# A change to a kernel

A Trainium2 kernel in Tile for eight cores. Each change is traced through the code before it is run; then its result is given, and at the end why.

## The inputs

From the reference program:

~~~python
kernel_name = 'mk_decoder_postln_d1_seqx_r4_7a6ce6'
~~~

The reference program's inputs, by name, type and shape, before any split over the cores:

~~~text
x: bfloat16 [4, 512, 256]
ctx_1024: bfloat16 [4, 512, 256]
L0_attn_Wq: bfloat16 [256, 256]
L0_attn_bq: bfloat16 [256]
L0_attn_Wk: bfloat16 [256, 256]
L0_attn_bk: bfloat16 [256]
L0_attn_Wv: bfloat16 [256, 256]
L0_attn_bv: bfloat16 [256]
L0_attn_Wo: bfloat16 [256, 256]
L0_attn_bo: bfloat16 [256]
L0_xattn_Wq: bfloat16 [256, 256]
L0_xattn_bq: bfloat16 [256]
L0_xattn_Wk: bfloat16 [256, 256]
L0_xattn_bk: bfloat16 [256]
L0_xattn_Wv: bfloat16 [256, 256]
L0_xattn_bv: bfloat16 [256]
L0_xattn_Wo: bfloat16 [256, 256]
L0_xattn_bo: bfloat16 [256]
L0_ffn_gate_w: bfloat16 [256, 8]
L0_ffn_gate_b: bfloat16 [8]
L0_ffn_w1: bfloat16 [8, 256, 1024]
L0_ffn_b1: bfloat16 [8, 1024]
L0_ffn_w2: bfloat16 [8, 1024, 256]
L0_ffn_b2: bfloat16 [8, 256]
L0_ffn_ws1: bfloat16 [256, 1024]
L0_ffn_bs1: bfloat16 [1024]
L0_ffn_ws2: bfloat16 [1024, 256]
L0_ffn_bs2: bfloat16 [256]
~~~

## The kernel

This version passes the check below.

~~~python
import ml_dtypes
import numpy as np
from contextlib import ExitStack
import concourse.bass as bass
from concourse import mybir
F32 = mybir.dt.float32
BF = mybir.dt.bfloat16
U32 = mybir.dt.uint32
AF = mybir.ActivationFunctionType
ALU = mybir.AluOpType
AX = mybir.AxisListType
PE = mybir.EngineType.PE
ACT = mybir.EngineType.Activation
NEG = -1e30
def input_shard_spec():
    return {
        "x": (("core_a", "core_b"), None, None),
        "ctx_1024": (("core_a", "core_b"), None, None),
    }
def _const_ident():
    return np.eye(128, dtype=np.float32).astype(ml_dtypes.bfloat16)
def _const_bf():
    k = np.arange(128)[:, None]
    q = np.arange(128)[None, :]
    utri = (k <= q).astype(np.float32)
    ones = np.ones((128, 128), np.float32)
    iota = np.tile(np.arange(1, 129, dtype=np.float32)[None, :], (128, 1))
    iota8 = np.tile(np.arange(8, dtype=np.float32)[None, :], (128, 1))
    return np.concatenate([utri, ones, iota, iota8], axis=1).astype(ml_dtypes.bfloat16)
def _const_mask():
    m = np.zeros((2, 128, 4, 256), np.float32)
    p = np.arange(128)
    for h in range(2):
        for t in range(2):
            qpos = ((3 - t) if h else t) * 128 + p
            for kb in range(4):
                kpos = kb * 128 + p
                m[h, :, kb, t * 128:(t + 1) * 128] = np.where(kpos[:, None] > qpos[None, :], NEG, 0.0)
    return m.reshape(2, 128, 1024).astype(ml_dtypes.bfloat16)
def _const_f32():
    p = np.arange(128)
    even = ((p // 16) % 2 == 0).astype(np.float32)
    return np.stack([even, 1.0 - even, np.full(128, 1e-5, np.float32), np.zeros(128, np.float32)], axis=1)
def kernel(tc, ins, outs):
    nc = tc.nc
    out = outs[0]
    V, S, T, G, P = nc.vector, nc.scalar, nc.tensor, nc.gpsimd, nc.sync
    id_d = nc.inline_tensor(_const_ident(), name="cident")
    cb_d = nc.inline_tensor(_const_bf(), name="cbf")
    cm_d = nc.inline_tensor(_const_mask(), name="cmask")
    cf_d = nc.inline_tensor(_const_f32(), name="cf32")
    with ExitStack() as es:
        sb = es.enter_context(tc.sbuf_pool(name="sb", bufs=1))
        wk = es.enter_context(tc.sbuf_pool(name="wk", bufs=2))
        es.enter_context(tc.manual_schedule(engines={PE, ACT}))
        pools = ExitStack()
        cur = {}
        def phase(name, n_big, n_sm):
            pools.close()
            cur["p"] = pools.enter_context(tc.psum_pool(name=name, bufs=1, reuse_waits="tile"))
            cur["n"] = (n_big, n_sm)
        def sm(name, dt=F32):
            return cur["p"].tile([128, 512 if dt is F32 else 1024], dt, name=name, tag="sm", bufs=cur["n"][1])
        def big(name):
            return cur["p"].tile([128, 2, 512], F32, name=name, tag="big", bufs=cur["n"][0])
        phase("psA", 0, 8)
        x = ins["x"]
        ctx = ins["ctx_1024"]
        def wview(key):
            return ins[key].rearrange("(c p) n -> p c n", p=128)
        def wtile(nm):
            return sb.tile([128, 2, 256], BF, name=nm)
        xs = sb.tile([128, 4, 256], BF, name="xs")
        P.dma_start(out=xs[:], in_=x[0, :, :].rearrange("(t p) n -> p t n", p=128))
        ident = sb.tile([128, 128], BF, name="ident")
        S.dma_start(out=ident[:], in_=id_d[:, :])
        wk1, wq1, wv1, wo1 = wtile("wk1"), wtile("wq1"), wtile("wv1"), wtile("wo1")
        S.dma_start(out=wk1[:], in_=wview("L0_attn_Wk"))
        S.dma_start(out=wq1[:], in_=wview("L0_attn_Wq"))
        S.preload_act_table_set("natural_log_exp_and_others")
        brow1 = sb.tile([6, 128], BF, name="brow1")
        for i, key in enumerate(("L0_attn_bk", "L0_attn_bq", "L0_attn_bv")):
            G.dma_start(out=brow1[2 * i:2 * i + 2, :], in_=ins[key].rearrange("(a b) -> a b", b=128))
        h_t = T.partition_id() % 2
        h_g = G.partition_id() % 2
        mask = sb.tile([128, 4, 256], BF, name="mask")
        G.dma_start(out=mask[:], in_=cm_d[bass.ds(h_g, 1), :, :].rearrange("a p (k n) -> (a p) k n", k=4))
        P.dma_start(out=wv1[:], in_=wview("L0_attn_Wv"))
        P.dma_start(out=wo1[:], in_=wview("L0_attn_Wo"))
        cb = sb.tile([128, 392], BF, name="cb")
        P.dma_start(out=cb[:], in_=cb_d[:, :])
        utri = cb[:, 0:128]
        ones = cb[:, 128:256]
        iota = cb[:, 256:384]
        iota8 = cb[:, 384:392]
        orow = sb.tile([1, 4 * 256 + 8], BF, name="orow")
        rows = ("L0_attn_bo", "L0_xattn_bv", "L0_xattn_bo", "L0_ffn_bs2")
        def orow_load(i):
            G.dma_start(out=orow[:, i * 256:(i + 1) * 256], in_=ins[rows[i]].rearrange("(a b) -> a b", a=1))
        orow_load(0)
        xo = sb.tile([128, 2, 256], BF, name="xo")
        for t in range(2):
            G.dma_start(out=xo[:, t, :], in_=x[0, bass.ds(h_g * ((3 - 2 * t) * 128) + t * 128, 128), :])
        cs = sb.tile([128, 4, 256], BF, name="cs")
        P.dma_start(out=cs[:], in_=ctx[0, :, :].rearrange("(t p) n -> p t n", p=128))
        xw = sb.tile([128, 4, 2, 256], BF, name="xw")
        for i, key in enumerate(("L0_xattn_Wk", "L0_xattn_Wv", "L0_xattn_Wq", "L0_xattn_Wo")):
            P.dma_start(out=xw[:, i], in_=wview(key))
        brow2 = sb.tile([76, 128], BF, name="brow2")
        cf = sb.tile([128, 4], F32, name="cf")
        G.dma_start(out=cf[:], in_=cf_d[:, :])
        r = 0
        brofs = {}
        for key, n in (("L0_xattn_bq", 2), ("L0_xattn_bk", 2), ("L0_ffn_bs1", 8)):
            G.dma_start(out=brow2[r:r + n, :], in_=ins[key].rearrange("(a b) -> a b", b=128))
            brofs[key] = r
            r += n
        G.dma_start(out=brow2[r:r + 64, :], in_=ins["L0_ffn_b1"].rearrange("e (a b) -> (e a) b", b=128))
        brofs["L0_ffn_b1"] = r
        nb2 = r + 64
        for i in range(1, 4):
            orow_load(i)
        G.dma_start(out=orow[:, 1024:1032], in_=ins["L0_ffn_gate_b"].rearrange("(a b) -> a b", a=1))
        gw = sb.tile([128, 2, 8], BF, name="gw")
        P.dma_start(out=gw[:], in_=wview("L0_ffn_gate_w"))
        b2 = sb.tile([8, 256], BF, name="b2")
        P.dma_start(out=b2[:], in_=ins["L0_ffn_b2"][:, :])
        ws1 = sb.tile([128, 2, 1024], BF, name="ws1")
        P.dma_start(out=ws1[:], in_=wview("L0_ffn_ws1"))
        ws2 = sb.tile([128, 8, 256], BF, name="ws2")
        P.dma_start(out=ws2[:], in_=ins["L0_ffn_ws2"].rearrange("(m p) n -> p m n", p=128))
        w1 = []
        w2 = []
        for e2 in range(4):
            a = sb.tile([128, 2, 2, 1024], BF, name=f"w1_{e2}")
            P.dma_start(out=a[:], in_=ins["L0_ffn_w1"][2 * e2:2 * e2 + 2].rearrange("e (c p) n -> p e c n", p=128))
            b = sb.tile([128, 2, 8, 256], BF, name=f"w2_{e2}")
            P.dma_start(out=b[:], in_=ins["L0_ffn_w2"][2 * e2:2 * e2 + 2].rearrange("e (m p) n -> p e m n", p=128))
            w1 += [a[:, 0], a[:, 1]]
            w2 += [b[:, 0], b[:, 1]]
        zz = sb.tile([128, 512], BF, name="zz")
        V.memset(zz[:], 0.0)
        def warm(n, w=512):
            pz = sm("pz")
            for _ in range(n):
                T.matmul(pz[:, 0:w], lhsT=zz[:, 0:128], rhs=zz[:, 0:w], start=True, stop=True, skip_group_check=True)
        warm(6)
        xT = sb.tile([128, 2, 512], BF, name="xT")
        for c in range(2):
            pt = sm("pt_x", BF)
            for t in range(4):
                T.transpose(pt[:, t * 128:(t + 1) * 128], xs[:, t, c * 128:(c + 1) * 128], ident[:])
            (S.copy if c else V.tensor_copy)(out=xT[:, c, :], in_=pt[:, 0:512])
        bcol1 = sb.tile([128, 6], F32, name="bcol1")
        pt = sm("pt_b1", BF)
        T.transpose(pt[:, 0:6], brow1[:, :], ident[0:6, 0:6])
        V.tensor_copy(out=bcol1[:], in_=pt[:, 0:6])
        KT = sb.tile([128, 2, 512], BF, name="KT")
        QT = sb.tile([128, 2, 256], BF, name="QT")
        VT = sb.tile([128, 2, 512], BF, name="VT")
        def proj512(w, dst, b0):
            for m in range(2):
                pk = sm("pk")
                for c in range(2):
                    T.matmul(pk[:], lhsT=w[:, c, m * 128:(m + 1) * 128], rhs=xT[:, c, :], start=c == 0, stop=c == 1)
                if m == 0:
                    V.tensor_scalar(out=dst[:, 0, :], in0=pk[:], scalar1=bcol1[:, b0:b0 + 1], scalar2=None, op0=ALU.add)
                else:
                    S.activation(out=dst[:, 1, :], in_=pk[:], func=AF.Identity, bias=bcol1[:, b0 + 1:b0 + 2])
        def blk(t):
            return h_t * ((3 - 2 * t) * 128) + t * 128
        proj512(wk1, KT, 0)
        for m in range(2):
            pq = sm("pq")
            for t in range(2):
                for c in range(2):
                    T.matmul(pq[:, t * 128:(t + 1) * 128], lhsT=wq1[:, c, m * 128:(m + 1) * 128],
                             rhs=xT[:, c, bass.ds(blk(t), 128)], start=c == 0, stop=c == 1)
            if m == 0:
                V.tensor_scalar(out=QT[:, 0, :], in0=pq[:, 0:256], scalar1=bcol1[:, 2:3], scalar2=None, op0=ALU.add)
            else:
                S.activation(out=QT[:, 1, :], in_=pq[:, 0:256], func=AF.Identity, bias=bcol1[:, 3:4])
        PT = sb.tile([128, 4, 256], BF, name="PT")
        for kb in range(4):
            if kb % 2 == 0:
                sc = sm("sc")
            o = sc[:, (kb % 2) * 256:(kb % 2) * 256 + 256]
            for m in range(2):
                T.matmul(o, lhsT=KT[:, m, kb * 128:(kb + 1) * 128], rhs=QT[:, m, :], start=m == 0, stop=False)
            T.matmul(o, lhsT=ident[:], rhs=mask[:, kb, :], start=False, stop=True)
            if kb % 2:
                S.activation(out=PT[:, kb - 1:kb + 1, :].rearrange("p k n -> p (k n)"), in_=sc[:], func=AF.Exp,
                             scale=1.0 / 16)
        proj512(wv1, VT, 4)
        VE = sb.tile([128, 4, 257], BF, name="VE")
        G.memset(VE[:, :, 256:257], 1.0)
        for t in range(4):
            if t % 2 == 0:
                pv = sm("pv2")
            o = pv[:, (t % 2) * 256:(t % 2) * 256 + 256]
            for m in range(2):
                T.matmul(o, lhsT=VT[:, m, t * 128:(t + 1) * 128], rhs=wo1[:, m, :], start=m == 0, stop=False)
            T.matmul(o, lhsT=ones[0:1, :], rhs=orow[:, 0:256], start=False, stop=True)
            if t % 2:
                (S.copy if t == 3 else V.tensor_copy)(out=VE[:, t - 1:t + 1, 0:256],
                                                      in_=pv[:].rearrange("p (t n) -> p t n", t=2))
        def ln_stats(xin, pfx):
            st = wk.tile([128, 6], F32, name="st", tag=f"st{pfx}")
            V.bn_stats(out=st[:], in_=xin)
            mv = wk.tile([128, 2], F32, name="mv", tag=f"mv{pfx}")
            V.bn_aggr(out=mv[:], in_=st[:])
            ln = wk.tile([128, 1], F32, name="ln", tag=f"ln{pfx}")
            S.activation(out=ln[:], in_=mv[:, 1:2], func=AF.Ln, bias=cf[:, 2:3])
            rs = wk.tile([128, 1], F32, name="rs", tag=f"rs{pfx}")
            S.activation(out=rs[:], in_=ln[:], func=AF.Exp, scale=-0.5)
            return mv, rs
        def ln_apply(eng, o, xin, mv, rs):
            eng.tensor_scalar(out=o, in0=xin, scalar1=mv[:, 0:1], scalar2=rs[:], op0=ALU.subtract, op1=ALU.mult)
        x1f = sb.tile([128, 2, 256], F32, name="x1f")
        x1b = sb.tile([128, 2, 256], BF, name="x1b")
        lself = sb.tile([128, 2], F32, name="lself")
        def self_pv(q):
            po = sm("po")
            for k in range(4):
                T.matmul(po[:, 0:257], lhsT=PT[:, k, q * 128:(q + 1) * 128], rhs=VE[:, k, :], start=k == 0, stop=k == 3)
            ri = wk.tile([128, 1], F32, name="ri")
            V.reciprocal(out=ri[:], in_=po[:, 256:257])
            xp = wk.tile([128, 256], F32, name="xp")
            V.scalar_tensor_tensor(out=xp[:], in0=po[:, 0:256], scalar=ri[:], in1=xo[:, q, :], op0=ALU.mult, op1=ALU.add)
            mv, rs = ln_stats(xp[:], "a")
            ln_apply(V, x1b[:, q, :], xp[:], mv, rs)
            ln_apply(G, x1f[:, q, :], xp[:], mv, rs)
        cT = sb.tile([128, 2, 384], BF, name="cT")
        xwT = sb.tile([128, 4, 2, 256], BF, name="xwT")
        K2 = [sb.tile([128, 2, 384], BF, name=f"K2_{par}") for par in range(2)]
        V2 = sb.tile([128, 3, 16, 17], BF, name="V2")
        bcol = sb.tile([128, nb2], F32, name="bcol")
        G.memset(V2[:, :, :, 16:17], 1.0)
        def bc(key, i):
            o = brofs[key] + i
            return bcol[:, o:o + 1]
        def xw_transpose(i):
            pt = sm("pt_w", BF)
            for ec in range(2):
                for fc in range(2):
                    o = ec * 256 + fc * 128
                    T.transpose(pt[:, o:o + 128], xw[:, i, fc, ec * 128:(ec + 1) * 128], ident[:])
            (V.tensor_copy if i % 2 else S.copy)(out=xwT[:, i].rearrange("p c n -> p (c n)"), in_=pt[:, 0:512])
        for c in range(2):
            pt = sm("pt_c", BF)
            for t in range(3):
                T.transpose(pt[:, t * 128:(t + 1) * 128],
                            cs[:].rearrange("p t n -> p (t n)")[:, bass.ds(2 * blk(t) + c * 128, 128)], ident[:])
            (S.copy if c else V.tensor_copy)(out=cT[:, c, :], in_=pt[:, 0:384])
        xw_transpose(0)
        xw_transpose(1)
        self_pv(0)
        self_pv(1)
        pt = sm("pt_b", BF)
        T.transpose(pt[:, 0:nb2], brow2[:, :], ident[0:nb2, 0:nb2])
        V.tensor_copy(out=bcol[:], in_=pt[:, 0:nb2])
        for m in range(2):
            pk = sm("pk2")
            for c in range(2):
                T.matmul(pk[:, 0:384], lhsT=xwT[:, 0, c, m * 128:(m + 1) * 128], rhs=cT[:, c, :], start=c == 0, stop=c == 1)
            for par in range(2):
                V.tensor_scalar(out=K2[par][:, m, :], in0=pk[:, 0:384], scalar1=bc("L0_xattn_bk", m),
                                scalar2=cf[:, par:par + 1], op0=ALU.add, op1=ALU.mult)
        xw_transpose(2)
        for t in range(3):
            if t % 2 == 0:
                pv = sm("pv3")
            o = pv[:, (t % 2) * 256:(t % 2) * 256 + 256]
            for c in range(2):
                T.matmul(o, lhsT=cT[:, c, t * 128:(t + 1) * 128], rhs=xwT[:, 1, c, :], start=c == 0, stop=False)
            T.matmul(o, lhsT=ones[0:1, :], rhs=orow[:, 256:512], start=False, stop=True)
            if t == 1:
                S.copy(out=V2[:, 0:2, :, 0:16], in_=pv[:].rearrange("p (t h d) -> p t h d", d=16, t=2))
        S.copy(out=V2[:, 2, :, 0:16], in_=pv[:, 0:256].rearrange("p (h d) -> p h d", d=16))
        def transpose256(src, name):
            dst = sb.tile([128, 2, 256], BF, name=name)
            for t in range(2):
                pt = sm("pt_" + name, BF)
                for c in range(2):
                    T.transpose(pt[:, c * 128:(c + 1) * 128], src[:, t, c * 128:(c + 1) * 128], ident[:])
                V.tensor_copy(out=dst[:, :, t * 128:(t + 1) * 128], in_=pt[:, 0:256].rearrange("p (c n) -> p c n", c=2))
            return dst
        x1T = transpose256(x1b, "x1T")
        Q2 = sb.tile([128, 2, 256], BF, name="Q2")
        for m in range(2):
            pq = sm("pq2")
            for c in range(2):
                T.matmul(pq[:, 0:256], lhsT=xwT[:, 2, c, m * 128:(m + 1) * 128], rhs=x1T[:, c, :], start=c == 0, stop=c == 1)
            if m == 0:
                V.tensor_scalar(out=Q2[:, m, :], in0=pq[:, 0:256], scalar1=bc("L0_xattn_bq", m), scalar2=None, op0=ALU.add)
            else:
                S.activation(out=Q2[:, m, :], in_=pq[:, 0:256], func=AF.Identity, bias=bc("L0_xattn_bq", m))
        xw_transpose(3)
        phase("psB", 2, 4)
        units = []
        for c in range(2):
            units += [("own", c, par, gp) for par in range(2) for gp in range(2)] + [("nbr", c, 0, gp) for gp in range(2)]
        pps = {}
        AC = {}
        def scores(u):
            kind, c, par, gp = units[u]
            s2 = big("sc2")
            if kind == "own":
                for gi in range(2):
                    g = gp * 2 + gi
                    rows = slice(32 * g, 32 * g + 32)
                    for kb in range(2):
                        T.matmul(s2[:, gi, kb * 256:(kb + 1) * 256], lhsT=K2[par][rows, c, kb * 128:(kb + 1) * 128],
                                 rhs=Q2[rows, c, :], start=True, stop=True, tile_position=(32 * g, 0))
                pp = wk.tile([128, 2, 2, 256], BF, name="pp", tag="pp", bufs=4)
                S.activation(out=pp[:].rearrange("p a b n -> p a (b n)"), in_=s2[:], func=AF.Exp, scale=0.25)
            else:
                for gi in range(2):
                    g = gp * 2 + gi
                    rows = slice(32 * g, 32 * g + 32)
                    for pa in range(2):
                        T.matmul(s2[:, gi, pa * 128:(pa + 1) * 128], lhsT=K2[pa][rows, c, 256:384],
                                 rhs=Q2[rows, c, 128:256], start=True, stop=True, tile_position=(32 * g, 0))
                pp = wk.tile([128, 2, 2, 128], BF, name="pn", tag="pn", bufs=3)
                S.activation(out=pp[:].rearrange("p a b n -> p a (b n)"), in_=s2[:, :, 0:256], func=AF.Exp, scale=0.25)
            pps[u] = pp
        def pv_unit(u):
            kind, c, par, gp = units[u]
            pp = pps[u]
            if (c, 0) not in AC:
                for q in range(2):
                    AC[c, q] = [sm("AC")[:, 0:272].rearrange("p (a h d) -> p a h d", a=2, h=8), True]
            def mm(q, a, hh, lhsT, kb, last):
                t = AC[c, q]
                T.matmul(t[0][:, a, hh, :], lhsT=lhsT, rhs=V2[:, kb, c * 8 + hh, :], start=t[1], stop=last, skip_group_check=True)
                t[1] = False
            if kind == "own":
                for q in range(2):
                    for gi in range(2):
                        hh = (gp * 2 + gi) * 2 + par
                        for kb in range(2):
                            w = pp[:, gi, kb, q * 128:(q + 1) * 128]
                            if kb == q:
                                mm(q, 0, hh, w, kb, True)
                            mm(q, 1, hh, w, kb, kb == 1 and q == 0)
            else:
                for gi in range(2):
                    for pa in range(2):
                        mm(1, 1, (gp * 2 + gi) * 2 + pa, pp[:, gi, pa, :], 2, True)
        tO = sb.tile([128, 2, 2, 2, 128], BF, name="tO")
        lx = sb.tile([128, 4, 2, 8], F32, name="lx")
        def combine(c, q):
            t = AC[c, q][0]
            rr = wk.tile([128, 2, 8], F32, name="rr")
            V.reciprocal(out=rr[:], in_=t[:, :, :, 16])
            V.tensor_tensor(out=tO[:, q, c].rearrange("p a (h d) -> p a h d", d=16), in0=t[:, :, :, 0:16],
                            in1=rr[:].unsqueeze(3).to_broadcast([128, 2, 8, 16]), op=ALU.mult)
        for u in range(2):
            scores(u)
        for u in range(len(units)):
            kind, c, par, gp = units[u]
            if u + 2 < len(units):
                scores(u + 2)
            pv_unit(u)
            if kind == "own" and (par, gp) == (1, 1):
                combine(c, 0)
            if kind == "nbr" and gp == 1:
                combine(c, 1)
        x2f = sb.tile([128, 2, 256], F32, name="x2f")
        x2b = sb.tile([128, 2, 256], BF, name="x2b")
        OT = sb.tile([128, 2, 2, 128], BF, name="OT")
        for q in range(2):
            pt = sm("pt_o")
            for c in range(2):
                for a in range(2):
                    T.matmul(pt[:, c * 128:(c + 1) * 128], lhsT=tO[:, q, c, a, :], rhs=ident[:], start=a == 0, stop=a == 1)
            V.tensor_copy(out=OT[:, q].rearrange("p c n -> p (c n)"), in_=pt[:, 0:256])
            po = sm("po2")[:, 0:256]
            for c in range(2):
                T.matmul(po, lhsT=OT[:, q, c, :], rhs=xwT[:, 3, c, :], start=c == 0, stop=False)
            T.matmul(po, lhsT=ones[0:1, :], rhs=orow[:, 512:768], start=False, stop=True)
            xp = wk.tile([128, 256], F32, name="xp2")
            V.tensor_tensor(out=xp[:], in0=po, in1=x1f[:, q, :], op=ALU.add)
            mv, rs = ln_stats(xp[:], "b")
            ln_apply(V, x2b[:, q, :], xp[:], mv, rs)
            ln_apply(G, x2f[:, q, :], xp[:], mv, rs)
        S.preload_act_table_set("gelu_and_others")
        phase("psC", 0, 6)
        x2T = transpose256(x2b, "x2T")
        pg = sm("pg")
        for t in range(2):
            o = pg[:, t * 8:(t + 1) * 8]
            for c in range(2):
                T.matmul(o, lhsT=x2T[:, c, t * 128:(t + 1) * 128], rhs=gw[:, c, :], start=c == 0, stop=False)
            T.matmul(o, lhsT=ones[0:1, :], rhs=orow[:, 1024:1032], start=False, stop=True)
        lg = sb.tile([128, 2, 8], F32, name="lg")
        V.tensor_copy(out=lg[:].rearrange("p t e -> p (t e)"), in_=pg[:, 0:16])
        mx = sb.tile([128, 2, 8], F32, name="mx")
        ix = sb.tile([128, 2, 8], U32, name="ix")
        for t in range(2):
            V.max(out=mx[:, t, :], in_=lg[:, t, :])
            V.max_index(out=ix[:, t, :], in_max=mx[:, t, :], in_values=lg[:, t, :])
        ixf = sb.tile([128, 2, 2], F32, name="ixf")
        V.tensor_copy(out=ixf[:], in_=ix[:, :, 0:2])
        oh = sb.tile([128, 2, 2, 8], F32, name="oh")
        for t in range(2):
            V.tensor_tensor(out=oh[:, t], in0=iota8.unsqueeze(1).to_broadcast([128, 2, 8]),
                            in1=ixf[:, t, :].unsqueeze(2).to_broadcast([128, 2, 8]), op=ALU.is_equal)
        Mb = sb.tile([128, 2, 8], BF, name="Mb")
        V.tensor_tensor(out=Mb[:], in0=oh[:, :, 0, :], in1=oh[:, :, 1, :], op=ALU.add)
        df = sb.tile([128, 2], F32, name="df")
        G.tensor_tensor(out=df[:], in0=mx[:, :, 0], in1=mx[:, :, 1], op=ALU.subtract)
        th = sb.tile([128, 2], F32, name="th")
        S.activation(out=th[:], in_=df[:], func=AF.Tanh, scale=0.5)
        wt = sb.tile([128, 2, 2], F32, name="wt")
        G.tensor_scalar(out=wt[:, :, 0], in0=th[:], scalar1=0.5, scalar2=0.5, op0=ALU.mult, op1=ALU.add)
        G.tensor_scalar(out=wt[:, :, 1], in0=th[:], scalar1=-0.5, scalar2=0.5, op0=ALU.mult, op1=ALU.add)
        ohw = sb.tile([128, 2, 2, 8], F32, name="ohw")
        for t in range(2):
            G.tensor_tensor(out=ohw[:, t], in0=oh[:, t], in1=wt[:, t, :].unsqueeze(2).to_broadcast([128, 2, 8]), op=ALU.mult)
        Cf = sb.tile([128, 2, 8], F32, name="Cf")
        G.tensor_tensor(out=Cf[:], in0=ohw[:, :, 0, :], in1=ohw[:, :, 1, :], op=ALU.add)
        Cb = sb.tile([128, 2, 8], BF, name="Cb")
        G.tensor_copy(out=Cb[:], in_=Cf[:])
        yac = cur["p"].tile([128, 512], F32, name="yac")
        ptb = cur["p"].tile([128, 512], F32, name="ptb")
        yacc = [yac[:, t * 256:(t + 1) * 256] for t in range(2)]
        hs = sb.tile([128, 8, 256], BF, name="hs")
        def shared1(half):
            for bk in range(2):
                ph = sm("phs")
                for mi in range(2):
                    m = 4 * half + 2 * bk + mi
                    for c in range(2):
                        T.matmul(ph[:, mi * 256:(mi + 1) * 256], lhsT=ws1[:, c, m * 128:(m + 1) * 128], rhs=x2T[:, c, :],
                                 start=c == 0, stop=c == 1)
                for mi in range(2):
                    m = 4 * half + 2 * bk + mi
                    S.activation(out=hs[:, m, :], in_=ph[:, mi * 256:(mi + 1) * 256], func=AF.Gelu,
                                 bias=bc("L0_ffn_bs1", m))
        shared1(0)
        shared1(1)
        pp_ = sm("ppos")
        T.matmul(pp_[:, 0:16], lhsT=utri, rhs=Mb[:].rearrange("p t e -> p (t e)"), start=True, stop=False)
        T.matmul(pp_[:, 8:16], lhsT=ones, rhs=Mb[:, 0, :], start=False, stop=True)
        vpos = sb.tile([128, 16], F32, name="vpos")
        V.tensor_tensor(out=vpos[:], in0=pp_[:, 0:16], in1=Mb[:].rearrange("p t e -> p (t e)"), op=ALU.mult)
        Pe = sb.tile([128, 8, 2, 128], BF, name="Pe")
        PeW = sb.tile([128, 8, 2, 128], BF, name="PeW")
        for e in range(8):
            for t in range(2):
                V.tensor_scalar(out=Pe[:, e, t, :], in0=iota, scalar1=vpos[:, t * 8 + e:t * 8 + e + 1], scalar2=None,
                                op0=ALU.is_equal)
                G.tensor_scalar(out=PeW[:, e, t, :], in0=iota, scalar1=vpos[:, t * 8 + e:t * 8 + e + 1],
                                scalar2=Cf[:, t, e:e + 1], op0=ALU.is_equal, op1=ALU.mult)
        for t in range(2):
            for m in range(8):
                T.matmul(yacc[t], lhsT=hs[:, m, t * 128:(t + 1) * 128], rhs=ws2[:, m, :], start=(m == 0 and t == 0), stop=False,
                         skip_group_check=True)
            T.matmul(yacc[t], lhsT=ones[0:1, :], rhs=orow[:, 768:1024], start=False, stop=False, skip_group_check=True)
        CT = sb.tile([8, 2, 128], BF, name="CT")
        XT, hT, PTe, Y = {}, {}, {}, {}
        def dispatch(e):
            pgx = sm("pgx")
            for c in range(2):
                for t in range(2):
                    T.matmul(pgx[:, c * 128:(c + 1) * 128], lhsT=x2b[:, t, c * 128:(c + 1) * 128], rhs=Pe[:, e, t, :],
                             start=t == 0, stop=t == 1)
            XT[e] = wk.tile([128, 2, 128], BF, name="XT", tag="XT", bufs=2)
            V.tensor_copy(out=XT[e][:].rearrange("p c n -> p (c n)"), in_=pgx[:, 0:256])
        def slots_t(e):
            o = ptb[:, (e % 2) * 256:(e % 2) * 256 + 256]
            for t in range(2):
                T.matmul(o[:, t * 128:(t + 1) * 128], lhsT=PeW[:, e, t, :], rhs=ident[:], start=True, stop=True)
            PTe[e] = wk.tile([128, 256], BF, name="PTe", tag="PTe", bufs=3)
            V.tensor_copy(out=PTe[e][:], in_=o)
        def first(e):
            hT[e] = wk.tile([128, 8, 128], BF, name="hT", tag="hT", bufs=2)
            for bk in range(2):
                phe = sm("phe")
                for mi in range(4):
                    m = 4 * bk + mi
                    for c in range(2):
                        T.matmul(phe[:, mi * 128:(mi + 1) * 128], lhsT=w1[e][:, c, m * 128:(m + 1) * 128], rhs=XT[e][:, c, :],
                                 start=c == 0, stop=c == 1)
                for mi in range(4):
                    m = 4 * bk + mi
                    S.activation(out=hT[e][:, m, :], in_=phe[:, mi * 128:(mi + 1) * 128], func=AF.Gelu,
                                 bias=bc("L0_ffn_b1", e * 8 + m))
        def second(e):
            py = sm("py")
            for m in range(8):
                T.matmul(py[:, 0:256], lhsT=hT[e][:, m, :], rhs=w2[e][:, m, :], start=m == 0, stop=m == 7)
            Y[e] = wk.tile([128, 256], BF, name="Y", tag="Y", bufs=2)
            V.tensor_copy(out=Y[e][:], in_=py[:, 0:256])
        def scatter(e):
            for t in range(2):
                T.matmul(yacc[t], lhsT=PTe[e][:, t * 128:(t + 1) * 128], rhs=Y[e][:], start=False, stop=e == 7,
                         skip_group_check=True)
        dispatch(0)
        for e in range(8):
            first(e)
            if e == 0:
                for t in range(2):
                    pc = sm("pcT", BF)
                    T.transpose(pc[0:8, 0:128], Cb[:, t, :], ident[:])
                    V.tensor_copy(out=CT[:, t, :], in_=pc[0:8, 0:128])
            if e + 1 < 8:
                dispatch(e + 1)
            slots_t(e)
            if e == 0:
                for t in range(2):
                    T.matmul(yacc[t], lhsT=CT[:, t, :], rhs=b2[:], start=False, stop=False, skip_group_check=True)
            if e >= 2:
                scatter(e - 2)
            if e >= 1:
                second(e - 1)
        S.preload_act_table_set("natural_log_exp_and_others")
        second(7)
        scatter(6)
        scatter(7)
        mine = sb.tile([128, 2, 256], BF, name="mine")
        every = sb.tile([128, 8, 512], BF, name="every")
        for t in range(2):
            xp = wk.tile([128, 256], F32, name="xp3")
            V.tensor_tensor(out=xp[:], in0=yacc[t], in1=x2f[:, t, :], op=ALU.add)
            mv, rs = ln_stats(xp[:], "c")
            ln_apply(V, mine[:, t, :], xp[:], mv, rs)
        with tc.collective(replica_groups=[list(range(8))], shared_outs=[every[:]], sems=1) as cc:
            (recv,) = cc.sems
            cc.remote_dma_broadcast_einops(every[:], mine[:].rearrange("p t n -> p (t n)"), remote_sem=recv,
                                           repeat="R p f -> S p R f")
            cc.wait_inc(recv, 16, acquire=[every[:]])
        ev = every[:].rearrange("p r (t n) -> p r t n", t=2)
        for b in range(4):
            P.dma_start(out=out[b, 0:256, :].rearrange("(t p) n -> p t n", p=128), in_=ev[:, 2 * b])
            S.dma_start(out=out[b, 384:512, :], in_=ev[:, 2 * b + 1, 0])
            S.dma_start(out=out[b, 256:384, :], in_=ev[:, 2 * b + 1, 1])
        pools.close()
~~~

## The check

Each version is built for the chip and then run in the instruction-level simulator with its race detector on. The run must end, and the outputs must be finite and agree with the reference within bounds. A version can fail by a data race, a semaphore race, a deadlock, NaN or inf, wrong values, a read of memory that it has not written, or a refusal by the build. The simulator fills memory that was never written with NaN and refuses most reads of bytes that still belong to an earlier tile. Tile gives a tile its slot at its first write; tiles of one tag take their slots in the order in which the code first writes them, while other ready work may be reordered; a deadlock over slots is found when the kernel is built.

## Change 1, to the kernel above

~~~diff
--- before.py
+++ after.py
@@ -26,7 +26,8 @@
     ones = np.ones((128, 128), np.float32)
     iota = np.tile(np.arange(1, 129, dtype=np.float32)[None, :], (128, 1))
     iota8 = np.tile(np.arange(8, dtype=np.float32)[None, :], (128, 1))
-    return np.concatenate([utri, ones, iota, iota8], axis=1).astype(ml_dtypes.bfloat16)
+    even = ((np.arange(128) // 16) % 2 == 0).astype(np.float32)[:, None]
+    return np.concatenate([utri, ones, iota, iota8, even, 1.0 - even], axis=1).astype(ml_dtypes.bfloat16)
 def _const_mask():
     m = np.zeros((2, 128, 4, 256), np.float32)
     p = np.arange(128)
@@ -37,10 +38,6 @@
                 kpos = kb * 128 + p
                 m[h, :, kb, t * 128:(t + 1) * 128] = np.where(kpos[:, None] > qpos[None, :], NEG, 0.0)
     return m.reshape(2, 128, 1024).astype(ml_dtypes.bfloat16)
-def _const_f32():
-    p = np.arange(128)
-    even = ((p // 16) % 2 == 0).astype(np.float32)
-    return np.stack([even, 1.0 - even, np.full(128, 1e-5, np.float32), np.zeros(128, np.float32)], axis=1)
 def kernel(tc, ins, outs):
     nc = tc.nc
     out = outs[0]
@@ -48,7 +45,6 @@
     id_d = nc.inline_tensor(_const_ident(), name="cident")
     cb_d = nc.inline_tensor(_const_bf(), name="cbf")
     cm_d = nc.inline_tensor(_const_mask(), name="cmask")
-    cf_d = nc.inline_tensor(_const_f32(), name="cf32")
     with ExitStack() as es:
         sb = es.enter_context(tc.sbuf_pool(name="sb", bufs=1))
         wk = es.enter_context(tc.sbuf_pool(name="wk", bufs=2))
@@ -70,6 +66,13 @@
             return ins[key].rearrange("(c p) n -> p c n", p=128)
         def wtile(nm):
             return sb.tile([128, 2, 256], BF, name=nm)
+        zz = sb.tile([128, 512], BF, name="zz")
+        V.memset(zz[:], 0.0)
+        def warm(n, w=512):
+            pz = sm("pz")
+            for _ in range(n):
+                T.matmul(pz[:, 0:w], lhsT=zz[:, 0:128], rhs=zz[:, 0:w], start=True, stop=True, skip_group_check=True)
+        warm(5)
         xs = sb.tile([128, 4, 256], BF, name="xs")
         P.dma_start(out=xs[:], in_=x[0, :, :].rearrange("(t p) n -> p t n", p=128))
         ident = sb.tile([128, 128], BF, name="ident")
@@ -87,64 +90,65 @@
         G.dma_start(out=mask[:], in_=cm_d[bass.ds(h_g, 1), :, :].rearrange("a p (k n) -> (a p) k n", k=4))
         P.dma_start(out=wv1[:], in_=wview("L0_attn_Wv"))
         P.dma_start(out=wo1[:], in_=wview("L0_attn_Wo"))
-        cb = sb.tile([128, 392], BF, name="cb")
+        cs = sb.tile([128, 4, 256], BF, name="cs")
+        P.dma_start(out=cs[:], in_=ctx[0, :, :].rearrange("(t p) n -> p t n", p=128))
+        cb = sb.tile([128, 394], BF, name="cb")
         P.dma_start(out=cb[:], in_=cb_d[:, :])
         utri = cb[:, 0:128]
         ones = cb[:, 128:256]
         iota = cb[:, 256:384]
         iota8 = cb[:, 384:392]
-        orow = sb.tile([1, 4 * 256 + 8], BF, name="orow")
-        rows = ("L0_attn_bo", "L0_xattn_bv", "L0_xattn_bo", "L0_ffn_bs2")
-        def orow_load(i):
-            G.dma_start(out=orow[:, i * 256:(i + 1) * 256], in_=ins[rows[i]].rearrange("(a b) -> a b", a=1))
-        orow_load(0)
         xo = sb.tile([128, 2, 256], BF, name="xo")
         for t in range(2):
             G.dma_start(out=xo[:, t, :], in_=x[0, bass.ds(h_g * ((3 - 2 * t) * 128) + t * 128, 128), :])
-        cs = sb.tile([128, 4, 256], BF, name="cs")
-        P.dma_start(out=cs[:], in_=ctx[0, :, :].rearrange("(t p) n -> p t n", p=128))
+        bo_b = sb.tile([128, 256], BF, name="bo_b")
+        G.dma_start(out=bo_b[:], in_=ins["L0_attn_bo"].rearrange("(a n) -> a n", a=1).to_broadcast([128, 256]))
         xw = sb.tile([128, 4, 2, 256], BF, name="xw")
         for i, key in enumerate(("L0_xattn_Wk", "L0_xattn_Wv", "L0_xattn_Wq", "L0_xattn_Wo")):
             P.dma_start(out=xw[:, i], in_=wview(key))
         brow2 = sb.tile([76, 128], BF, name="brow2")
-        cf = sb.tile([128, 4], F32, name="cf")
-        G.dma_start(out=cf[:], in_=cf_d[:, :])
         r = 0
         brofs = {}
-        for key, n in (("L0_xattn_bq", 2), ("L0_xattn_bk", 2), ("L0_ffn_bs1", 8)):
+        for key, n in (("L0_xattn_bk", 2), ("L0_xattn_bq", 2), ("L0_ffn_bs1", 8)):
             G.dma_start(out=brow2[r:r + n, :], in_=ins[key].rearrange("(a b) -> a b", b=128))
             brofs[key] = r
             r += n
         G.dma_start(out=brow2[r:r + 64, :], in_=ins["L0_ffn_b1"].rearrange("e (a b) -> (e a) b", b=128))
         brofs["L0_ffn_b1"] = r
         nb2 = r + 64
-        for i in range(1, 4):
-            orow_load(i)
-        G.dma_start(out=orow[:, 1024:1032], in_=ins["L0_ffn_gate_b"].rearrange("(a b) -> a b", a=1))
+        orow = sb.tile([1, 3 * 256 + 8], BF, name="orow")
+        for i, key in enumerate(("L0_xattn_bv", "L0_xattn_bo", "L0_ffn_bs2")):
+            G.dma_start(out=orow[:, i * 256:(i + 1) * 256], in_=ins[key].rearrange("(a b) -> a b", a=1))
+        G.dma_start(out=orow[:, 768:776], in_=ins["L0_ffn_gate_b"].rearrange("(a b) -> a b", a=1))
         gw = sb.tile([128, 2, 8], BF, name="gw")
         P.dma_start(out=gw[:], in_=wview("L0_ffn_gate_w"))
         b2 = sb.tile([8, 256], BF, name="b2")
         P.dma_start(out=b2[:], in_=ins["L0_ffn_b2"][:, :])
         ws1 = sb.tile([128, 2, 1024], BF, name="ws1")
-        P.dma_start(out=ws1[:], in_=wview("L0_ffn_ws1"))
         ws2 = sb.tile([128, 8, 256], BF, name="ws2")
-        P.dma_start(out=ws2[:], in_=ins["L0_ffn_ws2"].rearrange("(m p) n -> p m n", p=128))
         w1 = []
         w2 = []
-        for e2 in range(4):
-            a = sb.tile([128, 2, 2, 1024], BF, name=f"w1_{e2}")
-            P.dma_start(out=a[:], in_=ins["L0_ffn_w1"][2 * e2:2 * e2 + 2].rearrange("e (c p) n -> p e c n", p=128))
-            b = sb.tile([128, 2, 8, 256], BF, name=f"w2_{e2}")
-            P.dma_start(out=b[:], in_=ins["L0_ffn_w2"][2 * e2:2 * e2 + 2].rearrange("e (m p) n -> p e m n", p=128))
-            w1 += [a[:, 0], a[:, 1]]
-            w2 += [b[:, 0], b[:, 1]]
-        zz = sb.tile([128, 512], BF, name="zz")
-        V.memset(zz[:], 0.0)
-        def warm(n, w=512):
-            pz = sm("pz")
-            for _ in range(n):
-                T.matmul(pz[:, 0:w], lhsT=zz[:, 0:128], rhs=zz[:, 0:w], start=True, stop=True, skip_group_check=True)
-        warm(6)
+        def moe_weight_loads(after):
+            V.tensor_copy(out=ws1[0:1, 0, 0:1], in_=after)
+            P.dma_start(out=ws1[:], in_=wview("L0_ffn_ws1"))
+            P.dma_start(out=ws2[:], in_=ins["L0_ffn_ws2"].rearrange("(m p) n -> p m n", p=128))
+            for e2 in range(4):
+                a = sb.tile([128, 2, 2, 1024], BF, name=f"w1_{e2}")
+                P.dma_start(out=a[:], in_=ins["L0_ffn_w1"][2 * e2:2 * e2 + 2].rearrange("e (c p) n -> p e c n", p=128))
+                b = sb.tile([128, 2, 8, 256], BF, name=f"w2_{e2}")
+                P.dma_start(out=b[:], in_=ins["L0_ffn_w2"][2 * e2:2 * e2 + 2].rearrange("e (m p) n -> p e m n", p=128))
+                w1.extend([a[:, 0], a[:, 1]])
+                w2.extend([b[:, 0], b[:, 1]])
+        eps = sb.tile([128, 1], F32, name="eps")
+        V.memset(eps[:], 1e-5)
+        VE = sb.tile([128, 4, 257], BF, name="VE")
+        V.memset(VE[:, :, 256:257], 1.0)
+        V2 = sb.tile([128, 3, 16, 17], BF, name="V2")
+        V.memset(V2[:, :, :, 16:17], 1.0)
+        eo = sb.tile([128, 2], F32, name="eo")
+        V.tensor_copy(out=eo[:], in_=cb[:, 392:394])
+        xob = sb.tile([128, 2, 256], F32, name="xob")
+        G.tensor_tensor(out=xob[:], in0=xo[:], in1=bo_b[:].unsqueeze(1).to_broadcast([128, 2, 256]), op=ALU.add)
         xT = sb.tile([128, 2, 512], BF, name="xT")
         for c in range(2):
             pt = sm("pt_x", BF)
@@ -191,32 +195,62 @@
             if kb % 2:
                 S.activation(out=PT[:, kb - 1:kb + 1, :].rearrange("p k n -> p (k n)"), in_=sc[:], func=AF.Exp,
                              scale=1.0 / 16)
+        cT = sb.tile([128, 2, 384], BF, name="cT")
+        xwT = sb.tile([128, 4, 2, 256], BF, name="xwT")
+        K2f = sb.tile([128, 2, 384], BF, name="K2f")
+        K2 = [sb.tile([128, 2, 384], BF, name=f"K2_{par}") for par in range(2)]
+        bcol = sb.tile([128, nb2], F32, name="bcol")
+        def bc(key, i):
+            o = brofs[key] + i
+            return bcol[:, o:o + 1]
+        def xw_transpose(i, eng):
+            pt = sm("pt_w", BF)
+            for ec in range(2):
+                for fc in range(2):
+                    o = ec * 256 + fc * 128
+                    T.transpose(pt[:, o:o + 128], xw[:, i, fc, ec * 128:(ec + 1) * 128], ident[:])
+            (V.tensor_copy if eng is V else S.copy)(out=xwT[:, i].rearrange("p c n -> p (c n)"), in_=pt[:, 0:512])
         proj512(wv1, VT, 4)
-        VE = sb.tile([128, 4, 257], BF, name="VE")
-        G.memset(VE[:, :, 256:257], 1.0)
+        for c in range(2):
+            pt = sm("pt_c", BF)
+            for t in range(3):
+                T.transpose(pt[:, t * 128:(t + 1) * 128],
+                            cs[:].rearrange("p t n -> p (t n)")[:, bass.ds(2 * blk(t) + c * 128, 128)], ident[:])
+            V.tensor_copy(out=cT[:, c, :], in_=pt[:, 0:384])
+        xw_transpose(0, V)
         for t in range(4):
             if t % 2 == 0:
                 pv = sm("pv2")
             o = pv[:, (t % 2) * 256:(t % 2) * 256 + 256]
             for m in range(2):
-                T.matmul(o, lhsT=VT[:, m, t * 128:(t + 1) * 128], rhs=wo1[:, m, :], start=m == 0, stop=False)
-            T.matmul(o, lhsT=ones[0:1, :], rhs=orow[:, 0:256], start=False, stop=True)
+                T.matmul(o, lhsT=VT[:, m, t * 128:(t + 1) * 128], rhs=wo1[:, m, :], start=m == 0, stop=m == 1)
             if t % 2:
                 (S.copy if t == 3 else V.tensor_copy)(out=VE[:, t - 1:t + 1, 0:256],
                                                       in_=pv[:].rearrange("p (t n) -> p t n", t=2))
+        pt = sm("pt_b", BF)
+        T.transpose(pt[:, 0:nb2], brow2[:, :], ident[0:nb2, 0:nb2])
+        V.tensor_copy(out=bcol[:], in_=pt[:, 0:nb2])
+        for m in range(2):
+            pk = sm("pk2")
+            for c in range(2):
+                T.matmul(pk[:, 0:384], lhsT=xwT[:, 0, c, m * 128:(m + 1) * 128], rhs=cT[:, c, :], start=c == 0, stop=c == 1)
+            S.activation(out=K2f[:, m, :], in_=pk[:, 0:384], func=AF.Identity, bias=bc("L0_xattn_bk", m))
+            for par in range(2):
+                G.tensor_scalar(out=K2[par][:, m, :], in0=K2f[:, m, :], scalar1=eo[:, par:par + 1], scalar2=None, op0=ALU.mult)
         def ln_stats(xin, pfx):
             st = wk.tile([128, 6], F32, name="st", tag=f"st{pfx}")
             V.bn_stats(out=st[:], in_=xin)
             mv = wk.tile([128, 2], F32, name="mv", tag=f"mv{pfx}")
             V.bn_aggr(out=mv[:], in_=st[:])
             ln = wk.tile([128, 1], F32, name="ln", tag=f"ln{pfx}")
-            S.activation(out=ln[:], in_=mv[:, 1:2], func=AF.Ln, bias=cf[:, 2:3])
+            S.activation(out=ln[:], in_=mv[:, 1:2], func=AF.Ln, bias=eps[:])
             rs = wk.tile([128, 1], F32, name="rs", tag=f"rs{pfx}")
             S.activation(out=rs[:], in_=ln[:], func=AF.Exp, scale=-0.5)
             return mv, rs
         def ln_apply(eng, o, xin, mv, rs):
             eng.tensor_scalar(out=o, in0=xin, scalar1=mv[:, 0:1], scalar2=rs[:], op0=ALU.subtract, op1=ALU.mult)
         x1f = sb.tile([128, 2, 256], F32, name="x1f")
+        x1l = sb.tile([128, 2, 256], BF, name="x1l")
         x1b = sb.tile([128, 2, 256], BF, name="x1b")
         lself = sb.tile([128, 2], F32, name="lself")
         def self_pv(q):
@@ -226,57 +260,16 @@
             ri = wk.tile([128, 1], F32, name="ri")
             V.reciprocal(out=ri[:], in_=po[:, 256:257])
             xp = wk.tile([128, 256], F32, name="xp")
-            V.scalar_tensor_tensor(out=xp[:], in0=po[:, 0:256], scalar=ri[:], in1=xo[:, q, :], op0=ALU.mult, op1=ALU.add)
+            V.scalar_tensor_tensor(out=xp[:], in0=po[:, 0:256], scalar=ri[:], in1=xob[:, q, :], op0=ALU.mult, op1=ALU.add)
             mv, rs = ln_stats(xp[:], "a")
             ln_apply(V, x1b[:, q, :], xp[:], mv, rs)
             ln_apply(G, x1f[:, q, :], xp[:], mv, rs)
-        cT = sb.tile([128, 2, 384], BF, name="cT")
-        xwT = sb.tile([128, 4, 2, 256], BF, name="xwT")
-        K2 = [sb.tile([128, 2, 384], BF, name=f"K2_{par}") for par in range(2)]
-        V2 = sb.tile([128, 3, 16, 17], BF, name="V2")
-        bcol = sb.tile([128, nb2], F32, name="bcol")
-        G.memset(V2[:, :, :, 16:17], 1.0)
-        def bc(key, i):
-            o = brofs[key] + i
-            return bcol[:, o:o + 1]
-        def xw_transpose(i):
-            pt = sm("pt_w", BF)
-            for ec in range(2):
-                for fc in range(2):
-                    o = ec * 256 + fc * 128
-                    T.transpose(pt[:, o:o + 128], xw[:, i, fc, ec * 128:(ec + 1) * 128], ident[:])
-            (V.tensor_copy if i % 2 else S.copy)(out=xwT[:, i].rearrange("p c n -> p (c n)"), in_=pt[:, 0:512])
-        for c in range(2):
-            pt = sm("pt_c", BF)
-            for t in range(3):
-                T.transpose(pt[:, t * 128:(t + 1) * 128],
-                            cs[:].rearrange("p t n -> p (t n)")[:, bass.ds(2 * blk(t) + c * 128, 128)], ident[:])
-            (S.copy if c else V.tensor_copy)(out=cT[:, c, :], in_=pt[:, 0:384])
-        xw_transpose(0)
-        xw_transpose(1)
+            G.tensor_tensor(out=x1l[:, q, :], in0=x1f[:, q, :], in1=x1b[:, q, :], op=ALU.subtract)
         self_pv(0)
         self_pv(1)
-        pt = sm("pt_b", BF)
-        T.transpose(pt[:, 0:nb2], brow2[:, :], ident[0:nb2, 0:nb2])
-        V.tensor_copy(out=bcol[:], in_=pt[:, 0:nb2])
-        for m in range(2):
-            pk = sm("pk2")
-            for c in range(2):
-                T.matmul(pk[:, 0:384], lhsT=xwT[:, 0, c, m * 128:(m + 1) * 128], rhs=cT[:, c, :], start=c == 0, stop=c == 1)
-            for par in range(2):
-                V.tensor_scalar(out=K2[par][:, m, :], in0=pk[:, 0:384], scalar1=bc("L0_xattn_bk", m),
-                                scalar2=cf[:, par:par + 1], op0=ALU.add, op1=ALU.mult)
-        xw_transpose(2)
-        for t in range(3):
-            if t % 2 == 0:
-                pv = sm("pv3")
-            o = pv[:, (t % 2) * 256:(t % 2) * 256 + 256]
-            for c in range(2):
-                T.matmul(o, lhsT=cT[:, c, t * 128:(t + 1) * 128], rhs=xwT[:, 1, c, :], start=c == 0, stop=False)
-            T.matmul(o, lhsT=ones[0:1, :], rhs=orow[:, 256:512], start=False, stop=True)
-            if t == 1:
-                S.copy(out=V2[:, 0:2, :, 0:16], in_=pv[:].rearrange("p (t h d) -> p t h d", d=16, t=2))
-        S.copy(out=V2[:, 2, :, 0:16], in_=pv[:, 0:256].rearrange("p (h d) -> p h d", d=16))
+        xw_transpose(2, S)
+        xw_transpose(1, S)
+        moe_weight_loads(bcol[0:1, 0:1])
         def transpose256(src, name):
             dst = sb.tile([128, 2, 256], BF, name=name)
             for t in range(2):
@@ -295,8 +288,18 @@
                 V.tensor_scalar(out=Q2[:, m, :], in0=pq[:, 0:256], scalar1=bc("L0_xattn_bq", m), scalar2=None, op0=ALU.add)
             else:
                 S.activation(out=Q2[:, m, :], in_=pq[:, 0:256], func=AF.Identity, bias=bc("L0_xattn_bq", m))
-        xw_transpose(3)
-        phase("psB", 2, 4)
+        for t in range(3):
+            if t % 2 == 0:
+                pv = sm("pv3")
+            o = pv[:, (t % 2) * 256:(t % 2) * 256 + 256]
+            for c in range(2):
+                T.matmul(o, lhsT=cT[:, c, t * 128:(t + 1) * 128], rhs=xwT[:, 1, c, :], start=c == 0, stop=False)
+            T.matmul(o, lhsT=ones[0:1, :], rhs=orow[:, 0:256], start=False, stop=True)
+            if t == 1:
+                V.tensor_copy(out=V2[:, 0:2, :, 0:16], in_=pv[:].rearrange("p (t h d) -> p t h d", d=16, t=2))
+        V.tensor_copy(out=V2[:, 2, :, 0:16], in_=pv[:, 0:256].rearrange("p (h d) -> p h d", d=16))
+        xw_transpose(3, V)
+        phase("psB", 2, 2)
         units = []
         for c in range(2):
             units += [("own", c, par, gp) for par in range(2) for gp in range(2)] + [("nbr", c, 0, gp) for gp in range(2)]
@@ -355,6 +358,21 @@
             V.reciprocal(out=rr[:], in_=t[:, :, :, 16])
             V.tensor_tensor(out=tO[:, q, c].rearrange("p a (h d) -> p a h d", d=16), in0=t[:, :, :, 0:16],
                             in1=rr[:].unsqueeze(3).to_broadcast([128, 2, 8, 16]), op=ALU.mult)
+        OT = sb.tile([128, 2, 2, 128], BF, name="OT")
+        po2 = []
+        def out_transpose(c, q, eng):
+            pt = sm("pt_o")
+            for a in range(2):
+                T.matmul(pt[:, 0:128], lhsT=tO[:, q, c, a, :], rhs=ident[:], start=a == 0, stop=a == 1)
+            (S.copy if eng is S else V.tensor_copy)(out=OT[:, q, c, :], in_=pt[:, 0:128])
+        def out_start():
+            for q in range(2):
+                po2.append(cur["p"].tile([128, 256], F32, name="po2", tag=f"po2_{q}", bufs=1))
+                T.matmul(po2[q][:], lhsT=ident[:], rhs=x1b[:, q, :], start=True, stop=False)
+                T.matmul(po2[q][:], lhsT=ident[:], rhs=x1l[:, q, :], start=False, stop=False)
+                T.matmul(po2[q][:], lhsT=ones[0:1, :], rhs=orow[:, 256:512], start=False, stop=False)
+        def out_proj(c, q):
+            T.matmul(po2[q][:], lhsT=OT[:, q, c, :], rhs=xwT[:, 3, c, :], start=False, stop=c == 1)
         for u in range(2):
             scores(u)
         for u in range(len(units)):
@@ -366,24 +384,24 @@
                 combine(c, 0)
             if kind == "nbr" and gp == 1:
                 combine(c, 1)
+            if u == 7:
+                out_start()
+                for q in range(2):
+                    out_transpose(0, q, V)
+            if u == 8:
+                for q in range(2):
+                    out_proj(0, q)
         x2f = sb.tile([128, 2, 256], F32, name="x2f")
+        x2l = sb.tile([128, 2, 256], BF, name="x2l")
         x2b = sb.tile([128, 2, 256], BF, name="x2b")
-        OT = sb.tile([128, 2, 2, 128], BF, name="OT")
         for q in range(2):
-            pt = sm("pt_o")
-            for c in range(2):
-                for a in range(2):
-                    T.matmul(pt[:, c * 128:(c + 1) * 128], lhsT=tO[:, q, c, a, :], rhs=ident[:], start=a == 0, stop=a == 1)
-            V.tensor_copy(out=OT[:, q].rearrange("p c n -> p (c n)"), in_=pt[:, 0:256])
-            po = sm("po2")[:, 0:256]
-            for c in range(2):
-                T.matmul(po, lhsT=OT[:, q, c, :], rhs=xwT[:, 3, c, :], start=c == 0, stop=False)
-            T.matmul(po, lhsT=ones[0:1, :], rhs=orow[:, 512:768], start=False, stop=True)
-            xp = wk.tile([128, 256], F32, name="xp2")
-            V.tensor_tensor(out=xp[:], in0=po, in1=x1f[:, q, :], op=ALU.add)
+            out_transpose(1, q, S)
+            out_proj(1, q)
+            xp = po2[q]
             mv, rs = ln_stats(xp[:], "b")
             ln_apply(V, x2b[:, q, :], xp[:], mv, rs)
-            ln_apply(G, x2f[:, q, :], xp[:], mv, rs)
+            ln_apply(V, x2f[:, q, :], xp[:], mv, rs)
+            G.tensor_tensor(out=x2l[:, q, :], in0=x2f[:, q, :], in1=x2b[:, q, :], op=ALU.subtract)
         S.preload_act_table_set("gelu_and_others")
         phase("psC", 0, 6)
         x2T = transpose256(x2b, "x2T")
@@ -392,7 +410,7 @@
             o = pg[:, t * 8:(t + 1) * 8]
             for c in range(2):
                 T.matmul(o, lhsT=x2T[:, c, t * 128:(t + 1) * 128], rhs=gw[:, c, :], start=c == 0, stop=False)
-            T.matmul(o, lhsT=ones[0:1, :], rhs=orow[:, 1024:1032], start=False, stop=True)
+            T.matmul(o, lhsT=ones[0:1, :], rhs=orow[:, 768:776], start=False, stop=True)
         lg = sb.tile([128, 2, 8], F32, name="lg")
         V.tensor_copy(out=lg[:].rearrange("p t e -> p (t e)"), in_=pg[:, 0:16])
         mx = sb.tile([128, 2, 8], F32, name="mx")
@@ -457,7 +475,9 @@
             for m in range(8):
                 T.matmul(yacc[t], lhsT=hs[:, m, t * 128:(t + 1) * 128], rhs=ws2[:, m, :], start=(m == 0 and t == 0), stop=False,
                          skip_group_check=True)
-            T.matmul(yacc[t], lhsT=ones[0:1, :], rhs=orow[:, 768:1024], start=False, stop=False, skip_group_check=True)
+            T.matmul(yacc[t], lhsT=ones[0:1, :], rhs=orow[:, 512:768], start=False, stop=False, skip_group_check=True)
+            for xr in (x2b, x2l):
+                T.matmul(yacc[t], lhsT=ident[:], rhs=xr[:, t, :], start=False, stop=False, skip_group_check=True)
         CT = sb.tile([8, 2, 128], BF, name="CT")
         XT, hT, PTe, Y = {}, {}, {}, {}
         def dispatch(e):
@@ -522,10 +542,8 @@
         mine = sb.tile([128, 2, 256], BF, name="mine")
         every = sb.tile([128, 8, 512], BF, name="every")
         for t in range(2):
-            xp = wk.tile([128, 256], F32, name="xp3")
-            V.tensor_tensor(out=xp[:], in0=yacc[t], in1=x2f[:, t, :], op=ALU.add)
-            mv, rs = ln_stats(xp[:], "c")
-            ln_apply(V, mine[:, t, :], xp[:], mv, rs)
+            mv, rs = ln_stats(yacc[t], "c")
+            ln_apply(V, mine[:, t, :], yacc[t], mv, rs)
         with tc.collective(replica_groups=[list(range(8))], shared_outs=[every[:]], sems=1) as cc:
             (recv,) = cc.sems
             cc.remote_dma_broadcast_einops(every[:], mine[:].rearrange("p t n -> p (t n)"), remote_sem=recv,
~~~

### Trace

1. The diff, in order.
- Constants: `_const_f32` and `cf` go; `cb` grows from 392 to 394 columns, with even and odd flags at 392 and 393.
- `zz`, `warm` and `V.memset(zz[:], 0.0)` move to the top, and `warm(6)` becomes `warm(5)`.
- Loads: `cs` comes earlier, `bo_b` is a broadcast load, `orow` shrinks to 776 columns, and the `brow2` row order swaps bk and bq.
- FFN weights load inside `moe_weight_loads(after)`, behind a one-element write of `ws1`.
- `eps`, `eo`, `xob` are new; `VE` and `V2` ones are set on Vector.
- Phase A: context transposes, `xw_transpose`, `bcol` and K2 move earlier; K2 goes through `K2f` on GpSimd.
- `x1l` and `x2l` hold bf16 residues.
- `phase("psB", 2, 4)` becomes `phase("psB", 2, 2)`; new tags `po2_0` and `po2_1`; `out_start`, `out_transpose` and `out_proj` are called inside the unit loop at u == 7 and u == 8.
- Tail: layer norms read `po2[q]` and `yacc[t]` in PSUM; residuals enter by identity matmuls.

2. Constants. The new concatenation is 128+128+128+8+1+1 = 394 columns, matching `cb` at `[128, 394]`. `eo` copies 392:394, and 0 and 1 are exact in bf16. `eps` is memset before any `ln_stats`. No reader of `cf` is left: the two old uses became `eps[:]` and `eo[:, par:par + 1]`. Closed.

3. Does any `orow` slice point at the wrong row? Loads put bv at 0:256, bo at 256:512, bs2 at 512:768 and gate at 768:776. Readers: `pv3` uses 0:256, `out_start` 256:512, yacc 512:768, `pg` 768:776. All match. `brofs` is keyed, so the bk/bq swap follows along: bk 0, bq 2, bs1 4, b1 12, nb2 = 76, the height of `brow2`.

4. Does dropping the `L0_attn_bo` row from `VE` lose a term? The old code added bo to every value row, and dividing by the weight sum in column 256 gave exactly bo back. Now `xob` = xo + bo_b is added after the division. The sums agree. The pv2 group ends with `stop=m == 1`, so it has a proper last matmul.

5. Weights loaded late: is any read before its write? `moe_weight_loads(bcol[0:1, 0:1])` runs after the copy that writes `bcol`. The Vector write of `ws1[0:1, 0, 0:1]` and the DMA over all of `ws1` are a write-after-write on one tile, which Tile tracks. `w1` and `w2` are filled with `extend` at that call, before `first(0)` indexes `w1[0]`. Closed.

6. K2. ScalarE writes `K2f` with the bias, then GpSimd multiplies by `eo` in SBUF; GpSimd touches no PSUM here, which the Trainium skill (PSUM — Partial Sum Buffer) requires. `bcol` is written before this use. `x1l` and `x2l` on GpSimd read only SBUF. Closed.

7. PSUM space in phase B. `big` is `[128, 2, 512]` F32, 4096 bytes or two banks, times 2 = 4 banks. `sm` is 2048 bytes, one bank, times 2 = 2. `po2_0` and `po2_1`, 1024 bytes padded to a bank each, give 2. The total is 8 of 8 banks, so it fits. The fit is bought by reducing `sm` from 4 slots to 2.

8. Who holds the two `sm` slots, trip by trip? Units 0 to 3 are own for c = 0, units 4 and 5 nbr; 6 to 9 own for c = 1, 10 and 11 nbr.
- u = 0: `pv_unit(0)` makes `AC[0, 0]` and `AC[0, 1]`. The own branch runs `for q in range(2)`, so both are first written here: slots 0 and 1 are taken.
- u = 3: (par, gp) = (1, 1), `combine(0, 0)` reads `AC[0, 0]` for the last time.
- u = 5: nbr with gp = 1, `combine(0, 1)` ends `AC[0, 1]`.
- u = 6: `(1, 0) not in AC`, so `AC[1, 0]` and `AC[1, 1]` are made and both written in this unit. They wait for the two combines, which depend only on matmuls already issued. That succeeds; both slots are full again.

9. u = 7. `scores(9)` and `pv_unit(7)` run, then `out_start()` writes the `po2` tiles in their own banks. Next `out_transpose(0, 0, V)` executes `pt = sm("pt_o")`, a third live tile of tag `sm` with two slots. Could a slot be free by now? `AC[1, 0]` is last read by `combine(1, 0)`, called where (par, gp) == (1, 1) and c = 1, that is at u = 9. `AC[1, 1]` is last read by `combine(1, 1)` at u = 11. Neither has been reached. So the first `T.matmul(pt[:, 0:128], ...)` must wait for `combine(1, 0)`.

10. Can that combine happen while the matmul waits? It reads all heads of `AC[1, 0]`, so it needs the `mm(0, ...)` matmuls of `pv_unit(8)` and `pv_unit(9)`. They are written after `out_transpose` and run on TensorE. The line `es.enter_context(tc.manual_schedule(engines={PE, ACT}))` keeps TensorE in the order written, so the pt_o matmul stands ahead of them. The Trainium skill (TensorE: Matmul & The Clock Gate) gives MATMULs as starting and completing in program order, so the chip offers no overtaking either. The cycle is: pt_o write → release of `AC[1, 0]` → `combine(1, 0)` → `pv_unit(9)` on TensorE → pt_o write.

11. Does a lazily taken slot break the cycle? A slot is taken at first write, but both c = 1 accumulators are already written at u = 6, and `pt_o` comes after them in code order. The second transpose, for q = 1, would want the slot of `AC[1, 1]`, freed only after u = 11. Other tags lend nothing: `big` and `po2_*` are separate. The cycle holds.

12. Remaining places. The `po2` group: start on the first x1b matmul, then x1l, bias, `out_proj(0)`, and `stop=c == 1` at the end; each has its own bank, so no other start clears its bits. `bn_stats` and the two applies on `po2[q]` are Vector reads of PSUM with one PSUM tensor each, which is legal. `yacc` gets start only at t = 0, m = 0, and x2b and x2l add x2 back to near-float precision. No fault found.

13. Weighing: one fault, in the `sm` tag of phase B. It does not depend on timing, since the circular wait follows from the written TensorE order and the slot count. It should be found as a slot deadlock while the kernel is built, before any value is computed. The only doubt is whether manual order on TensorE is as strict as its name states.

Verdict before the run: it deadlocks (chance of passing: 4 in 100).

### Result

The version deadlocked.

~~~text
concourse.bass_interp.DeadlockException: Deadlock detected!
Tile pt_o_577 (needed by I-578, InstMatmult from kernel.py::366) is waiting for a slot of tag 'sm' of pool 'psB' (bufs=2); all of that tag's slots are held by AC_536, AC_537.
If the tiles on a line above must be live at the same time, raise bufs= for their tag or give some of them another tag.
Core 0, ins I-579, InstMatmult from kernel.py::366 deadlocked waiting for instruction I-578, InstMatmult from kernel.py::366 to start in instruction I-579
Core 0, ins I-580, InstTensorCopy from kernel.py::367 deadlocked waiting for instruction I-579, InstMatmult from kernel.py::366 to complete in instruction I-580
Core 0, ins I-582, InstMatmult from kernel.py::366 deadlocked waiting for instruction I-579, InstMatmult from kernel.py::366 to start in instruction I-582
Core 0, ins I-584, InstTensorCopy from kernel.py::367 deadlocked waiting for instruction I-583, InstMatmult from kernel.py::366 to complete in instruction I-584
Core 0, ins I-586, InstMatmult from kernel.py::325 deadlocked waiting for instruction I-583, InstMatmult from kernel.py::366 to start in instruction I-586
Core 0, ins I-587, InstMatmult from kernel.py::325 deadlocked waiting for instruction I-586, InstMatmult from concourse/ker
~~~

## Trying a fix

Steps 8 to 11 found this fault: `pt_o_577` is the tile of step 9, and `AC_536` and `AC_537` are `AC[1, 0]` and `AC[1, 1]` in the two `sm` slots of `psB`. The message is cut. Tag `big` can lend a slot, contrary to step 11.

~~~diff
--- before.py
+++ after.py
@@ -362,5 +362,5 @@
         po2 = []
         def out_transpose(c, q, eng):
-            pt = sm("pt_o")
+            pt = big("pt_o")[:, 0, :]
             for a in range(2):
                 T.matmul(pt[:, 0:128], lhsT=tO[:, q, c, a, :], rhs=ident[:], start=a == 0, stop=a == 1)
~~~

At u == 7 the two `big` slots hold the scores of units 8 and 9. Their only readers are exponentials already written on ScalarE, whose `pp` slots come from units 2 and 3, so both transposes can proceed. `scores(10)` then waits only for Vector copies. The late transposes wait for earlier exponentials alone. The total stays at 8 banks, and every `po2` group keeps its own bank. The remaining risk is a fault that the deadlock hid, in the tail or the values. Chance of passing: 87 in 100.

The patched version passed the check.

The run confirms that `pt_o` on tag `big` ends the deadlock and that no second fault showed; the patched version was not run on a chip. The patch cures the fault and keeps the early output work. `scores(10)` now waits for a `pt_o` copy. "alone" in the forecast is false: the late transposes also need `combine(1, q)`. Another way, not run, is to move `out_transpose(0, q, V)` behind `combine(1, 0)`, with `out_proj(0, q)` after it, since that matmul reads the `OT` written there.

## Why change 1 failed

The deciding rule, from the code and the message, is that a tile needs a free slot of its tag at its first write. When that first write is itself a matmul on a TensorE kept in written order, the release of that slot must not need a matmul written later there.

Before the change `sm` had 4 slots in this phase, and `pt_o` was first written after the unit loop.

On a chip. The build stops while the instructions are being ordered, so no program exists and nothing reaches a chip.

The trace in hindsight. The forecast was right, and steps 8 to 10 decided it.

Step 11 is false in "would want the slot of `AC[1, 1]`": any free `sm` slot serves, so the q = 1 tile could reuse q = 0's slot after its Vector copy. The cycle does not rest on it. "Other tags lend nothing" holds for the code as traced, so "contrary to step 11" in the try is wrong on this point; the patched version passes because `pt_o` itself moves to `big`.

Step 1 is false in saying that `xw_transpose` moves earlier as a whole: `xw_transpose(1)` moves from before `self_pv(0)` to after `xw_transpose(2, S)`. In step 4 "exactly" is too strong: `VE` is bf16, so the old code gave bo back only up to rounding. Neither touches the cause.

The doubt in step 13 about how strict the TensorE order is settles: the message shows later matmuls held behind I-579 and I-583. The bank count of 4 + 2 + 2 = 8 stands.

To carry over. When a change cuts a tag's `bufs` or moves a user of that tag, list the tiles of the tag alive at the new tile's first write. Check that at least one slot comes free without any instruction that must run after that write on an engine kept in written order, here TensorE or ScalarE.
